# Stage E: a token-index buffer for the scatter, with earlier release of gathered tiles and a later wait on scatter completion

A Trainium2 kernel in raw Bass, reviewed for correctness before it was run.

## The reference

~~~python
import numpy as np
import jax
import jax.numpy as jnp
def _softmax(x, axis=-1):
    return jax.nn.softmax(x, axis=axis)
def _gelu(x):
    return jax.nn.gelu(x, approximate=True)
def _silu(x):
    return jax.nn.silu(x)
def _sigmoid(x):
    return jax.nn.sigmoid(x)
def _layernorm(x, axis=-1, eps=1e-5):
    m = jnp.mean(x, axis=axis, keepdims=True)
    v = jnp.var(x, axis=axis, keepdims=True)
    return (x - m) / jnp.sqrt(v + eps)
def _scatter_add(tgt, idx, src, axis=0):
    return tgt.at[idx].add(src)
def _segment_sum(src, seg, n):
    return jax.ops.segment_sum(src, seg, n)
kernel_name = 'mk_metaformer_d1_conv_nchw256_0f2dba'
def setup_inputs(seed: int = 0):
    np.random.seed(seed)
    _w = jnp.asarray
    def _rec_inputs():
        import jax
        import jax.numpy as jnp
        _gk = jax.random.key(seed)
        x = -0.0009896 + 1 * jax.random.normal(jax.random.fold_in(_gk, 1), (2, 256, 56, 56), jnp.float32)
        return x
    x = _rec_inputs()
    def _L0_conv_setup():
        import jax, jax.numpy as jnp
        import numpy as np
        K = 7
        NH = 8
        def _window_start(L, k):
            i = jnp.arange(L)
            return jnp.clip(i - k // 2, 0, L - k)
        key = jax.random.key(seed)
        ks = jax.random.split(key, 5)
        B, C, H, W = (2, 256, 56, 56)
        return {'x': jax.random.normal(ks[0], (B, C, H, W), dtype=jnp.float32), 'w_qkv': jax.random.normal(ks[1], (3 * C, C), dtype=jnp.float32) * 0.02, 'b_qkv': jnp.zeros((3 * C,), dtype=jnp.float32), 'rpb': jax.random.normal(ks[2], (NH, 2 * K - 1, 2 * K - 1), dtype=jnp.float32) * 0.02, 'w_proj': jax.random.normal(ks[3], (C, C), dtype=jnp.float32) * 0.02, 'b_proj': jnp.zeros((C,), dtype=jnp.float32)}
    _L0_conv_all = _L0_conv_setup()
    _L0_conv_in = {k: v for k, v in _L0_conv_all.items() if k in ('w_qkv', 'b_qkv', 'rpb', 'w_proj', 'b_proj', )}
    del _L0_conv_all
    def _L0_ffn_setup():
        import jax, jax.numpy as jnp
        import numpy as np
        TOP_K = 2
        key = jax.random.key(seed)
        ks = jax.random.split(key, 4)
        B, L, D, H, E = (8, 4096, 256, 1024, 8)
        s = 0.02
        return {'x': jax.random.normal(ks[0], (B, L, D), jnp.float32), 'Wg': jax.random.normal(ks[1], (D, E), jnp.float32) * s, 'bg': jnp.zeros((E,), jnp.float32), 'W1': jax.random.normal(ks[2], (E, D, H), jnp.float32) * s, 'b1': jnp.zeros((E, H), jnp.float32), 'W2': jax.random.normal(ks[3], (E, H, D), jnp.float32) * s, 'b2': jnp.zeros((E, D), jnp.float32)}
    _L0_ffn_all = _L0_ffn_setup()
    _L0_ffn_in = {k: v for k, v in _L0_ffn_all.items() if k in ('Wg', 'bg', 'W1', 'b1', 'W2', 'b2', )}
    del _L0_ffn_all
    return {
        "x": x,
        "L0_conv_w_qkv": _L0_conv_in["w_qkv"],
        "L0_conv_b_qkv": _L0_conv_in["b_qkv"],
        "L0_conv_rpb": _L0_conv_in["rpb"],
        "L0_conv_w_proj": _L0_conv_in["w_proj"],
        "L0_conv_b_proj": _L0_conv_in["b_proj"],
        "L0_ffn_Wg": _L0_ffn_in["Wg"],
        "L0_ffn_bg": _L0_ffn_in["bg"],
        "L0_ffn_W1": _L0_ffn_in["W1"],
        "L0_ffn_b1": _L0_ffn_in["b1"],
        "L0_ffn_W2": _L0_ffn_in["W2"],
        "L0_ffn_b2": _L0_ffn_in["b2"],
    }
def reference(x, L0_conv_w_qkv, L0_conv_b_qkv, L0_conv_rpb, L0_conv_w_proj, L0_conv_b_proj, L0_ffn_Wg, L0_ffn_bg, L0_ffn_W1, L0_ffn_b1, L0_ffn_W2, L0_ffn_b2):
    import jax
    import jax.numpy as jnp
    def _L0_conv_ref(x, w_qkv, b_qkv, rpb, w_proj, b_proj):
        import jax, jax.numpy as jnp
        import numpy as np
        K = 7
        NH = 8
        def _window_start(L, k):
            i = jnp.arange(L)
            return jnp.clip(i - k // 2, 0, L - k)
        B, C, H, W = x.shape
        d = C // NH
        scale = d ** (-0.5)
        xh = jnp.transpose(x, (0, 2, 3, 1))
        qkv = xh @ w_qkv.T + b_qkv
        qkv = qkv.reshape(B, H, W, 3, NH, d).transpose(3, 0, 4, 1, 2, 5)
        q = qkv[0] * scale
        k = qkv[1]
        v = qkv[2]
        sh = _window_start(H, K)
        sw = _window_start(W, K)
        ri = sh[:, None] + jnp.arange(K)[None, :]
        ci = sw[:, None] + jnp.arange(K)[None, :]
        kw = k[:, :, ri[:, :, None, None], ci[None, None, :, :], :]
        vw = v[:, :, ri[:, :, None, None], ci[None, None, :, :], :]
        attn = jnp.einsum('bnhwd,bnhiwjd->bnhwij', q, kw)
        bih = ri - jnp.arange(H)[:, None] + (K - 1)
        biw = ci - jnp.arange(W)[:, None] + (K - 1)
        bias = rpb[:, bih[:, :, None, None], biw[None, None, :, :]]
        bias = bias.transpose(0, 1, 3, 2, 4)
        attn = attn + bias[None]
        a = jax.nn.softmax(attn.reshape(B, NH, H, W, K * K), axis=-1)
        a = a.reshape(B, NH, H, W, K, K)
        out = jnp.einsum('bnhwij,bnhiwjd->bnhwd', a, vw)
        out = out.transpose(0, 2, 3, 1, 4).reshape(B, H, W, C)
        out = out @ w_proj.T + b_proj
        return jnp.transpose(out, (0, 3, 1, 2))
    def _L0_ffn_ref(x, Wg, bg, W1, b1, W2, b2):
        import jax, jax.numpy as jnp
        import numpy as np
        TOP_K = 2
        B, L, D = x.shape
        E = W1.shape[0]
        xf = x.reshape(-1, D)
        gate_logits = xf @ Wg + bg
        top_w, top_i = jax.lax.top_k(gate_logits, TOP_K)
        top_w = jax.nn.softmax(top_w, axis=-1)
        w_dense = jnp.sum(jax.nn.one_hot(top_i, E, dtype=xf.dtype) * top_w[..., None], axis=1)
        out = jnp.zeros_like(xf)
        for e in range(E):
            h = jax.nn.gelu(xf @ W1[e] + b1[e], approximate=False)
            out = out + w_dense[:, e:e + 1] * (h @ W2[e] + b2[e])
        return out.reshape(B, L, D)
    def _gn(v, G=32, eps=1e-5):
        B_, C_, H_, W_ = v.shape
        g = v.reshape(B_, G, C_ // G, H_, W_)
        m = jnp.mean(g, axis=(2, 3, 4), keepdims=True)
        s = jnp.var(g, axis=(2, 3, 4), keepdims=True)
        return ((g - m) / jnp.sqrt(s + eps)).reshape(v.shape)
    def _ln_c(v, eps=1e-6):
        m = jnp.mean(v, axis=1, keepdims=True)
        s = jnp.var(v, axis=1, keepdims=True)
        return (v - m) / jnp.sqrt(s + eps)
    def _ln_t(v, eps=1e-5):
        m = jnp.mean(v, axis=-1, keepdims=True)
        s = jnp.var(v, axis=-1, keepdims=True)
        return (v - m) / jnp.sqrt(s + eps)
    def _to_tokens(v):
        B_, C_, H_, W_ = v.shape
        return v.reshape(B_, C_, H_ * W_).transpose(0, 2, 1)
    def _from_tokens(t, like):
        B_, C_, H_, W_ = like.shape
        return t.transpose(0, 2, 1).reshape(B_, C_, H_, W_)
    x = x + _L0_conv_ref(_ln_c(x), L0_conv_w_qkv, L0_conv_b_qkv, L0_conv_rpb, L0_conv_w_proj, L0_conv_b_proj)
    t = _to_tokens(x)
    t = t + _L0_ffn_ref(_ln_t(t), L0_ffn_Wg, L0_ffn_bg, L0_ffn_W1, L0_ffn_b1, L0_ffn_W2, L0_ffn_b2)
    x = _from_tokens(t, x)
    return x
_drawn_inputs = setup_inputs
def setup_inputs(seed=0):
    import zlib
    import numpy as np
    out = dict(_drawn_inputs(seed))
    spreads = {'L0_conv_b_qkv': (0.0, 0.1),
     'L0_conv_b_proj': (0.0, 0.1),
     'L0_ffn_bg': (0.0, 0.1),
     'L0_ffn_b1': (0.0, 0.307),
     'L0_ffn_b2': (0.0, 0.1)}
    factors = {'L0_conv_w_qkv': 3.096, 'L0_conv_rpb': 28.237}
    for name, (base, spread) in spreads.items():
        noise = np.random.default_rng([zlib.crc32(name.encode()), seed]).standard_normal(out[name].shape)
        drawn = base * np.exp(spread * noise) if base else spread * noise
        out[name] = jnp.asarray(drawn.astype(out[name].dtype))
    for name, factor in factors.items():
        out[name] = (out[name] * factor).astype(out[name].dtype)
    return out
~~~

## The kernel before

This version passed the check below.

Parts that the change does not touch are left out, as marked.

~~~python
import math
import concourse.bass as bass
from concourse import mybir
from contextlib import ExitStack
F32 = mybir.dt.float32
F16 = mybir.dt.float16
BF16 = mybir.dt.bfloat16
I32 = mybir.dt.int32
U32 = mybir.dt.uint32
ALU = mybir.AluOpType
ACT = mybir.ActivationFunctionType
AX = mybir.AxisListType
B, C, H, W = 2, 256, 56, 56
TOKENS = B * H * W
KC = C // 128
NH, HD, WIN = 8, 32, 7
HALF = WIN // 2
QR, QC = 8, 8
TQ = QR * QC
QT = 112
HP = NH // 2
VW = 4 * HD + 2
VROW = HP * VW
KR, KCOL = QR + WIN - 1, QC + WIN - 1
KEYS = KR * KCOL
BANDS = H // QR
COLS = W // QC
BAND = QR * W
GROUPS = TOKENS // BAND
TPG = BAND // QT
TILES = TOKENS // QT
KC_ROWS = KR // 2
CK = KC_ROWS * KCOL
MODC = 24
NEG = -30000.0
BIAS_R, BIAS_C = KR + HALF * 2, KCOL + HALF * 2
PAD_R, PAD_C = BIAS_R + QR - 1, BIAS_C + QC - 1
RPB = 2 * WIN - 1
E, FH = 8, 1024
HC = FH // 128
ST = 256
CHOICES = 2 * TOKENS
HT = ST // 2
NT = ((CHOICES + E * (HT - 1)) // HT + 1) // 2
PAIRS = E // 2
PAIR0 = NT - PAIRS - 3
CAP = TOKENS + ST
SPARE = 8 * ST
ROWS = E * CAP + SPARE
TAIL = C
ROW = TAIL + 1 + 2 * E
GPS, XS_RING = 4, 4
SIZES = [1, 2] + 11 * [GPS] + [2]
STEPS_C = len(SIZES)
WSCALE = 64.0
EW = KC * FH
WCH = EW // 2
MAXT = (TOKENS + ST - 1) // ST
# ... lines 59 to 62 left out
def attention_tiles(nc, c):
    def sb(name, shape, dt):
        return c.enter_context(nc.sbuf_tensor("h_" + name, shape, dt))
    def sem(name):
        return c.enter_context(nc.semaphore("h_" + name))
# ... lines 68 to 108 left out
def stage_a(nc, x, wqkv, bqk, brow, rpb, w1, ident, rpb_pad, rpb_cols, qk_hi, qk_lo, v_rows, bias, w1s, ht, q_mask, k_mask,
            ident16, bproj, op):
    with ExitStack() as c:
        def sb(name, shape, dt):
            return c.enter_context(nc.sbuf_tensor(name, shape, dt))
        def sem(name):
            return c.enter_context(nc.semaphore(name))
# ... lines 116 to 124 left out
        eps = sb("a_eps", [QT, 1], F32)
        xg = sb("a_x", [QT, 2, TPG, C], F32)
        xn = sb("a_xn", [QT, 2, TPG, C], F32)
        st6 = sb("a_st6", [QT, 2, TPG, 6], F32)
# ... lines 129 to 137 left out
        ps_t = c.enter_context(nc.psum_tensor("a_ps_t", [128, KC, 512], F32))
        ps_q = c.enter_context(nc.psum_tensor("a_ps_q", [128, 4, 512], F32))
        ps_v = c.enter_context(nc.psum_tensor("a_ps_v", [128, 2, 512], F32))
# ... lines 141 to 179 left out
        with nc.Block() as block:
            @block.sync
            def _(sp):
                def load(s, tok):
                    sp.dma_start(xg[:, s], x[bass.ds(tok, BAND), :].rearrange("(t p) c -> p t c", p=QT)
                                 ).then_inc(x_in[s], 16)
                def load_w1(s, e):
# ... lines 187 to 232 left out
            def _(dve):
# ... lines 234 to 238 left out
                def normalise(s):
                    dve.wait_ge(x_in[s], 16)
                    dve.sem_inc(x_in[s], -16)
                    for t in range(TPG):
                        last = dve.bn_stats(st6[:, s, t, :], xg[:, s, t, :])
                    last.then_inc(stat[s], 1)
                    dve.wait_ge(stat[s], 1)
# ... lines 246 to 248 left out
                def scale(s):
# ... lines 250 to 254 left out
                    for t in range(TPG):
                        last = dve.tensor_scalar(xn[:, s, t, :], xg[:, s, t, :], st2[:, s, t, 0:1], rs[:, s, t:t + 1],
                                                 ALU.subtract, ALU.mult)
                    last.then_inc(xn_ok[s], 1)
# ... lines 259 to 490 left out
def projection_rows(nc, c):
    def sb(name, shape, dt):
        return c.enter_context(nc.sbuf_tensor("p_" + name, shape, dt))
    return {
# ... lines 495 to 499 left out
        "b_ld": c.enter_context(nc.semaphore("p_b_ld")), "b_step": c.enter_context(nc.semaphore("p_b_step")),
    }
def opening(nc, c):
    def sb(name, shape, dt):
        return c.enter_context(nc.sbuf_tensor("o_" + name, shape, dt, side="right"))
    def sem(name):
        return c.enter_context(nc.semaphore("o_" + name))
    return {
# ... lines 508 to 512 left out
        "tri": sb("tri", [128, 2, 128], BF16),
        "tok": sb("tok", [128, TOKENS // 128], I32),
        "tc": sb("tiles", [1, T_CONSTS], F32),
        "a": sb("a", [128, 2, GPS, C], F32),
# ... lines 517 to 525 left out
def stage_b(nc, qk_hi, qk_lo, v_rows, bias, q_mask, k_mask, ident16, attn, x, wproj, wg, bg, ident, consts, tri,
            tok_no, tile_consts, op, ht):
    with ExitStack() as c:
        def sb(name, shape, dt):
            return c.enter_context(nc.sbuf_tensor(name, shape, dt))
        def sem(name):
            return c.enter_context(nc.semaphore(name))
        K2 = 2 * KEYS
        RING = 7
        LANES = 2 * TQ
        PVW = 2 * HD + 2
# ... lines 537 to 544 left out
        ps_s = c.enter_context(nc.psum_tensor("b_ps_s", [128, 4, 512], F32))
        ps_p = c.enter_context(nc.psum_tensor("b_ps_p", [128, 2, 1024], F16))
        ps_o = c.enter_context(nc.psum_tensor("b_ps_o", [128, 2, 512], F32))
# ... lines 548 to 566 left out
        TP = 2 * COLS
        SP_TILES = 2
        SPT = HP // 2
        SPS = COLS * SPT
        STEPS = TP * SPT
        CAST_LAG, T_LAG, EVAC_LAG, V_LAG = 2, 6, 5, 8
        NORM_LAG, FREE_LAG, STORE_LAG = 10, 11, 12
# ... lines 574 to 581 left out
        with nc.Block() as block:
# ... lines 583 to 778 left out
            def _(act):
# ... lines 780 to 789 left out
                def pair(r, r0, r0_next, first, last):
                    used = 0
                    for k in range(STEPS + (STORE_LAG + 2 if last else 0)):
# ... lines 793 to 809 left out
                        if ev is not None and ev < STEPS:
                            used += 1
                            act.wait_ge(t_ok, used)
                            act.copy(pt_sb[:, ev % 4, :, :].rearrange("p m q -> p (m q)").bitcast(I32),
                                     ps_p[0:CK, ev % 2, :].bitcast(I32)).then_inc(pt_ok, 1)
                    act.sem_inc(m_ok, -2 * STEPS)
                    act.sem_inc(t_ok, -used)
# ... lines 817 to 839 left out
def stage_c(nc, x, attn, w2, b1, b2, ident16, x1_out, slots_dram, spare, carry, w2s, keep, op):
    with ExitStack() as c:
        def sb(name, shape, dt):
            return c.enter_context(nc.sbuf_tensor(name, shape, dt))
        def sem(name):
            return c.enter_context(nc.semaphore(name))
# ... lines 846 to 848 left out
        xn = sb("c_xn", [128, 2, GPS, C], F32)
        xs = sb("c_xs", [128, XS_RING, GPS, ROW], I32)
        at = sb("c_at", [128, KC, GPS * 128], F32)
        xt = sb("c_xt", [128, KC, GPS * 128], F32)
# ... lines 853 to 860 left out
        row_f = sb("c_row_f", [128, 2 * GPS], F32)
        slot = sb("c_slot", [128, XS_RING, 2 * GPS], I32)
        w_in = sb("c_w_in", [128, 2, WCH], F32)
        n_t, cnt = keep["n_t"], keep["cnt"]
# ... lines 865 to 871 left out
        start = sb("c_start", [1, NT], F32)
        pad_no = sb("c_pad_no", [1, E], I32)
        expert_f = sb("c_expert_f", [1, NT], F32)
        ps_a = c.enter_context(nc.psum_tensor("c_ps_a", [128, KC, 512], F32))
        ps_p = c.enter_context(nc.psum_tensor("c_ps_p", [128, 2, 512], F32))
        ps_x = c.enter_context(nc.psum_tensor("c_ps_x", [128, KC, 512], F32))
        ps_g = c.enter_context(nc.psum_tensor("c_ps_g", [128, 512], F32))
        ps_r = c.enter_context(nc.psum_tensor("c_ps_r", [128, 512], F32))
# ... lines 880 to 925 left out
        with nc.Block() as block:
# ... lines 927 to 1084 left out
            def _(pool):
                def send(i):
# ... lines 1087 to 1089 left out
                    for b in range(2 * groups(i)):
                        pool.indirect_dma_start(out=slots_dram, out_offset=bass.IndirectOffsetOnAxis(
                            ap=slot[:, s, b:b + 1], axis=0), in_=xs[:, s, b // 2, :], in_offset=None).then_inc(sent[s], 16)
                for i in range(STEPS_C):
                    send(i)
# ... lines 1095 to 1097 left out
            def _(dve):
# ... lines 1099 to 1125 left out
                    dve.wait_ge(sd_ok, i + 1)
                    link(dve.reciprocal(rs[:, s, 0:n], sd[:, s, 0:n]))
                    dve.scalar_tensor_tensor(shift[:, s, 0:n], st2[:, s, 0:n, 0], -1.0, rs[:, s, 0:n], ALU.mult, ALU.mult
                                             ).then_inc(ab_ok, 1)
                def choose(i):
                    r, s, n = i % XS_RING, i % 2, groups(i)
                    if i == 0:
                        dve.wait_ge(k_in, 80)
                        link(dve.tensor_copy(carry[:, :], base))
                    dve.wait_ge(g_ok, i + 1)
                    if i >= XS_RING:
                        dve.wait_ge(sent[r], sent_before(i))
                    lg, top = xs_f[:, r, 0:n, TAIL + 1:TAIL + 1 + E], xs_f[:, r, 0:n, TAIL + 1 + E:ROW]
                    if n < GPS:
                        dve.memset(hot[:, s, 2 * n, :], 0.0)
                    link(dve.tensor_tensor(lg, ps_g[:, 0:n * E].rearrange("p (g e) -> p g e", g=n),
                                           b_g[:, :].rearrange("p (a e) -> p a e", a=1).to_broadcast([128, n, E]), ALU.add))
                    for g in range(n):
                        last = dve.max(top[:, g, :], lg[:, g, :])
                    link(last)
                    for g in range(n):
                        last = dve.max_index(top_i[:, g, :], top[:, g, :], lg[:, g, :])
                    link(last)
                    dve.tensor_tensor(hot[:, s, 0:2 * n, :].rearrange("p (g k) e -> p g k e", k=2),
                                      iota.rearrange("p (a b e) -> p a b e", a=1, b=1).to_broadcast([128, n, 2, E]),
                                      top_i[:, 0:n, 0:2].rearrange("p g (k a) -> p g k a", a=1).to_broadcast([128, n, 2, E]),
                                      ALU.is_equal).then_inc(hot_ok, 1)
                def place(i):
                    r, s, n = i % XS_RING, i % 2, 2 * groups(i)
                    dve.wait_ge(rank_ok, i + 1)
                    dve.tensor_tensor(pos[:, 0:n, :], ps_r[:, 0:n * E].rearrange("p (b e) -> p b e", e=E),
                                      carry[:, :].rearrange("p (a e) -> p a e", a=1).to_broadcast([128, n, E]), ALU.add)
                    link(dve.tensor_copy(xs[:, r, 0:n // 2, TAIL], tok_sb[:, begin(i):begin(i + 1)]))
                    dve.tensor_tensor(carry[:, :], ps_r[:, n * E:(n + 1) * E], carry[:, :], ALU.add).then_inc(pos_ok, 1)
                    link(dve.tensor_tensor(pos[:, 0:n, :], pos[:, 0:n, :], hot[:, s, 0:n, :], ALU.mult))
                    link(dve.tensor_reduce(row_f[:, 0:n], pos[:, 0:n, :], AX.X, ALU.add))
                    dve.tensor_copy(slot[:, r, 0:n], row_f[:, 0:n]).then_inc(row_ok, 1)
                def low_half(i):
                    r, n = i % XS_RING, groups(i)
                    dve.wait_ge(hi_ok, i + 1)
                    dve.tensor_tensor(xs16[:, r, 0:n, C:2 * C], xn[:, i % 2, 0:n], xs16[:, r, 0:n, 0:C], ALU.subtract
                                      ).then_inc(lo_ok, 1)
                def low_w2(p):
                    dve.wait_ge(w2_hi, p + 1)
                    dve.scalar_tensor_tensor(w2_part(1, p), w_in[:, p % 2], WSCALE, w2_part(0, p), ALU.mult, ALU.subtract
                                             ).then_inc(w2_free, 1)
                def tables():
                    dve.wait_ge(pos_ok, STEPS_C)
                    dve.tensor_copy(pad_no[:, :], carry[0:1, :]).then_inc(pad_ok, 1)
                    dve.memset(ones[:, :], 1.0)
                    dve.memset(n_end[:, 0:1], 0.0)
                    link(dve.tensor_tensor(cnt[:, :], carry[0:1, :], at_expert[:, 0:E], ALU.subtract))
                    link(dve.tensor_tensor(fill[:, :, :], cnt[:, :].rearrange("p (e a) -> p e a", a=1
                                                                              ).to_broadcast([1, E, MAXT]),
                                           full_at.rearrange("p (a n) -> p a n", a=1).to_broadcast([1, E, MAXT]), ALU.is_gt))
                    link(dve.tensor_reduce(n_t[:, :], fill[:, :, :], AX.X, ALU.add))
                    link(dve.tensor_tensor_scan(n_end[:, 1:E + 1], ones[:, :], n_t[:, :], 0.0, ALU.mult, ALU.add))
                    link(dve.scalar_tensor_tensor(first[:, :], n_end[:, :], -float(ST), at_expert, ALU.mult, ALU.add))
                    link(dve.tensor_tensor(past[:, :, :], tile_no.rearrange("p (t a) -> p t a", a=1).to_broadcast([1, NT, E]),
                                           n_end[:, 1:E + 1].rearrange("p (a e) -> p a e", a=1).to_broadcast([1, NT, E]),
                                           ALU.is_ge))
                    link(dve.tensor_reduce(expert_f[:, :], past[:, :, 0:E - 1], AX.X, ALU.add))
                    dve.tensor_copy(keep["tile_expert"][:, :], expert_f[:, :])
                    link(dve.tensor_tensor(jump[:, :], first[:, 1:E + 1], first[:, 0:E], ALU.subtract))
                    link(dve.tensor_tensor(move[:, :, :], past[:, :, :], jump[:, :].rearrange("p (a e) -> p a e", a=1
                                                                                            ).to_broadcast([1, NT, E]),
                                           ALU.mult))
                    link(dve.tensor_reduce(start[:, :], move[:, :, :], AX.X, ALU.add))
                    link(dve.scalar_tensor_tensor(keep["row_no"][:, :], tile_no, float(ST), start[:, :], ALU.mult, ALU.add))
                dve.memset(hot[:, :, :, :].rearrange("p s b e -> p (s b e)").bitcast(F32), 0.0).then_inc(ready, 1)
                for i in range(STEPS_C + 1):
                    if i < STEPS_C:
                        residual(i)
                        scales(i)
                    if i:
                        choose(i - 1)
                        low_half(i - 1)
                        place(i - 1)
                    if i < STEPS_C:
                        for p in parts[i]:
                            low_w2(p)
                tables()
def tables():
    import numpy as np
    p = np.arange(128)[:, None]
    route = [np.arange(E)[None] + 0 * p, CAP * np.arange(E)[None] + 0 * p]
    order = np.concatenate([np.arange(PAIR0), np.arange(NT - PAIRS, NT), np.arange(PAIR0, NT - PAIRS)])
    tiles = [CAP * np.arange(E + 1), order, ST * np.arange(MAXT) + HT, E - np.arange(E), HT * (np.arange(E) % 2)]
    tri = np.zeros((128, 2, 128), np.float32)
    tri[:, 0, :] = p < np.arange(128)[None]
    tri[:, 1, :] = 1
    spare = np.zeros((ST, ROW), np.int32)
    spare[:, TAIL] = TOKENS + np.arange(ST)
    tok_no = 128 * np.arange(TOKENS // 128)[None] + p
    return (np.concatenate(route, 1).astype(np.float32), np.concatenate(tiles)[None].astype(np.float32), tri,
            spare, tok_no.astype(np.int32))
C_CONSTS = 2 * E
T_CONSTS = E + 1 + NT + MAXT + 2 * E
def stage_e(nc, slots_dram, out, w1s, w2s, keep, tc, cf):
    with ExitStack() as c:
        def sb(name, shape, dt):
            return c.enter_context(nc.sbuf_tensor(name, shape, dt))
        def sem(name):
            return c.enter_context(nc.semaphore(name))
        U = 4
        LOOPED = NT // U * U - 2 * U
        assert LOOPED + 2 <= PAIR0
        halves = range(PAIR0, PAIR0 + PAIRS)
        id_e, b1_sb, b2_sb = keep["id"], keep["b1"], keep["b2"]
        tile_expert, row_no = keep["tile_expert"], keep["row_no"]
        xg = sb("e_xg", [128, U, 2, ROW], I32)
        xt = sb("e_xt", [128, 2, 2, 4, 128], F16)
        gf = sb("e_gf", [128, 4, ST], F32)
        g_hi = sb("e_g_hi", [128, 2, HC, ST], F16)
        g_lo = sb("e_g_lo", [128, 2, HC, ST], F16)
        y_f = sb("e_y_f", [128, 2, 2, C], F32)
        euler = sb("e_euler", [128, 2], F32)
        invert = sb("e_invert", [128, 2], F32)
        gap = sb("e_gap", [128, U, 2, 2], F32)
        ex = sb("e_ex", [128, 2], F32)
        gate = sb("e_gate", [128, U, 2], F32)
        y_sb = sb("e_y", [128, 2, 2, C], F32)
        rest = sb("e_rest", [1, E], F32)
        some = sb("e_some", [1, E], F32)
        count = sb("e_count", [1, E], F32)
        ones = sb("e_ones", [1, E], F32)
        begins = sb("e_begins", [1, E], F32)
        pick = sb("e_pick", [1, E, E], F32)
        pick_no = sb("e_pick_no", [1, 2, E, E], F32)
        half_no = sb("e_half_no", [1, 2, E], F32)
        taken = sb("e_taken", [1, E], F32)
        full_no = sb("e_full_no", [1, 2, E], F32)
        half_expert = sb("e_half_expert", [1, E], I32)
        half_row = sb("e_half_row", [1, E], I32)
        ps_x = c.enter_context(nc.psum_tensor("e_ps_x", [128, 2 * 4 * 128], F16))
        ps_h = c.enter_context(nc.psum_tensor("e_ps_h", [128, 4, 512], F32))
        ps_y = c.enter_context(nc.psum_tensor("e_ps_y", [128, 2, 512], F32))
        xg16 = xg[:, :, :, :].bitcast(F16)
        xg_f = xg[:, :, :, :].bitcast(F32)
        def result(ends, s, h):
            return ps_h[:, h, 0:C] if ends else ps_y[:, s, h * C:(h + 1) * C]
        xg_in = [sem(f"e_xg_in{i}") for i in range(U)]
        xg_free = sem("e_xg_free")
        x_tr = sem("e_x_tr")
        xt_ok = sem("e_xt_ok")
        h_ok = sem("e_h_ok")
        g_ok = sem("e_g_ok")
        gs_ok = sem("e_gs_ok")
        y_ok = sem("e_y_ok")
        yf_ok = sem("e_yf_ok")
        y_out = sem("e_y_out")
        y_free = sem("e_y_free")
        y_done = sem("e_y_done")
        gap_ok = sem("e_gap_ok")
        sum_ok = sem("e_sum_ok")
        pow_ok = sem("e_pow_ok")
        gate_ok = sem("e_gate_ok")
        table_step = sem("e_table_step")
        halves_ok = sem("e_halves_ok")
        with nc.Block() as block:
            @block.sync
            def _(sp):
                def load(j, n):
                    row = sp.value_load(row_no[0:1, bass.ds(n, 1)], min_val=0, max_val=ROWS - ST)
                    sp.dma_start(xg[:, j], slots_dram[bass.ds(row, ST), :].rearrange("(h p) c -> p h c", p=128)
                                 ).then_inc(xg_in[j], 16)
                for j in range(U):
                    load(j, j)
                with sp.Fori(0, LOOPED // U - 1) as i:
                    for j in range(U):
                        sp.wait_ge(xg_free, 1)
                        sp.sem_inc(xg_free, -1)
                        load(j, U * (i + 1) + j)
                sp.wait_ge(halves_ok, 2)
                for n in range(LOOPED, NT):
                    sp.wait_ge(xg_free, 1)
                    sp.sem_inc(xg_free, -1)
                    if n not in halves:
                        load(n % U, n)
                        continue
                    for h in range(2):
                        u = 2 * (n - PAIR0) + h
                        row = sp.value_load(half_row[0:1, u:u + 1], min_val=0, max_val=ROWS - HT)
                        sp.dma_start(xg[:, n % U, h], slots_dram[bass.ds(row, HT), :]).then_inc(xg_in[n % U], 16)
            @block.gpsimd
            def _(pool):
                def weigh(j):
                    pool.wait_ge(gap_ok, 1)
                    pool.sem_inc(gap_ok, -1)
                    pool.tensor_tensor(ex[:, :], gap[:, j, :, 0], gap[:, j, :, 1], ALU.add).then_inc(sum_ok, 1)
                    pool.wait_ge(sum_ok, 1)
                    pool.sem_inc(sum_ok, -1)
                    pool.tensor_tensor(ex[:, :], euler[:, :], ex[:, :], ALU.pow).then_inc(pow_ok, 1)
                    pool.wait_ge(pow_ok, 1)
                    pool.sem_inc(pow_ok, -1)
                    pool.tensor_scalar(ex[:, :], ex[:, :], 1.0, None, ALU.add).then_inc(sum_ok, 1)
                    pool.wait_ge(sum_ok, 1)
                    pool.sem_inc(sum_ok, -1)
                    pool.tensor_tensor(gate[:, j, :], ex[:, :], invert[:, :], ALU.pow).then_inc(gate_ok, 1)
                    pool.wait_ge(gate_ok, 1)
                    pool.sem_inc(gate_ok, -1)
                def landed(n):
                    pool.wait_ge(y_done, 32 * n)
                    pool.sem_inc(xg_free, 1)
                def scatter(j, h):
                    pool.indirect_dma_start(out=out, out_offset=bass.IndirectOffsetOnAxis(
                        ap=xg[:, j, h, TAIL:TAIL + 1], axis=0), in_=y_sb[:, j % 2, h, :], in_offset=None,
                        compute_op=ALU.add).then_inc(y_done, 16)
                def send(j, n, apart=False):
                    s = j % 2
                    pool.wait_ge(yf_ok, 1)
                    pool.sem_inc(yf_ok, -1)
                    for h in range(2):
                        last = pool.tensor_scalar(y_sb[:, s, h, :], y_f[:, s, h, :], gate[:, j, h:h + 1], None, ALU.mult)
                    last.then_inc(y_out, 1)
                    pool.wait_ge(y_out, 1)
                    pool.sem_inc(y_out, -1)
                    pool.sem_inc(y_free, 1)
                    for h in range(2):
                        if h and apart:
                            pool.wait_ge(y_done, 32 * n + 16)
                        scatter(j, h)
                def send_by_halves(j, n):
                    for h in range(2):
                        pool.wait_ge(yf_ok, h + 1)
                        pool.tensor_scalar(y_sb[:, j % 2, h, :], y_f[:, j % 2, h, :], gate[:, j, h:h + 1], None, ALU.mult
                                           ).then_inc(y_out, 1)
                        pool.wait_ge(y_out, h + 1)
                        if h == 0:
                            pool.wait_ge(y_done, 32 * n)
                        scatter(j, h)
                pool.memset(euler[:, :], math.e)
                pool.memset(invert[:, :], -1.0).then_inc(gate_ok, 1)
                pool.wait_ge(gate_ok, 1)
                pool.sem_inc(gate_ok, -1)
                weigh(0)
                weigh(1)
                for j in range(U):
                    if j:
                        landed(j)
                    weigh((j + 2) % U)
                    send(j, j)
                with pool.Fori(1, LOOPED // U) as i:
                    for j in range(U):
                        landed(U * i + j)
                        weigh((j + 2) % U)
                        send(j, U * i + j)
                for n in range(LOOPED, NT):
                    if n + 1 < NT:
                        landed(n)
                    if n + 2 < NT:
                        weigh((n + 2) % U)
                    if n + 1 < NT:
                        send(n % U, n, n in halves)
                    else:
                        send_by_halves(n % U, n)
                pool.wait_ge(y_done, 32 * NT)
            @block.tensor
            def _(pe):
                def turn(m):
                    landed = 32 if m in halves else 16
                    pe.wait_ge(xg_in[m % U], landed)
                    pe.sem_inc(xg_in[m % U], -landed)
                    for h in range(2):
                        for q in range(4):
                            last = pe.transpose(ps_x[:, (4 * h + q) * 128:(4 * h + q + 1) * 128],
                                                xg16[:, m % U, h, q * 128:(q + 1) * 128], id_e[:, :])
                    last.then_inc(x_tr, 1)
                def up(m, e, first):
                    s = m % 2
                    pe.wait_ge(xt_ok, 1)
                    pe.sem_inc(xt_ok, -1)
                    for hc in range(HC):
                        if not first or hc >= 4:
                            pe.wait_ge(gs_ok, hc - 3 + (0 if first else HC))
                        n = 0
                        for k in range(KC):
                            for w, p in ((0, 0), (0, 1), (1, 0)):
                                a = k * FH + hc * 128
                                mm = pe.matmul(ps_h[:, hc % 4, 0:ST],
                                               w1s[:, bass.ds(e, 1), w, a:a + 128].rearrange("p a n -> p (a n)"),
                                               xt[:, s, :, 2 * p + k, :], start=n == 0, stop=n == 3 * KC - 1)
                                n += 1
                        mm.then_inc(h_ok, 1)
                    if not first:
                        pe.sem_inc(gs_ok, -HC)
                def down(m, s, experts, first=0, last=6 * HC):
                    for i in range(first, last):
                        h, n = i // (3 * HC), i % (3 * HC)
                        hc, (g, w) = n // 3, ((g_hi, 0), (g_hi, 1), (g_lo, 0))[n % 3]
                        a = hc * C
                        mm = pe.matmul(result(m == NT - 1, s, h), g[:, s, hc, h * 128:(h + 1) * 128],
                                       w2s[:, bass.ds(experts[h], 1), w, a:a + C].rearrange("p a n -> p (a n)"),
                                       start=n == 0, stop=n == 3 * HC - 1)
                        if n == 3 * HC - 1 and (h or m == NT - 1):
                            mm.then_inc(y_ok, 1)
                def up_halves(m, experts, now):
                    s = m % 2
                    pe.wait_ge(xt_ok, 1)
                    pe.sem_inc(xt_ok, -1)
                    pe.wait_ge(gs_ok, HC)
                    for hc in range(HC):
                        if hc >= 4:
                            pe.wait_ge(gs_ok, hc - 3 + HC)
                        for h, e in enumerate(experts):
                            n = 0
                            for k in range(KC):
                                for w, p in ((0, 0), (0, 1), (1, 0)):
                                    a = k * FH + hc * 128
                                    mm = pe.matmul(ps_h[:, hc % 4, h * HT:(h + 1) * HT],
                                                   w1s[:, bass.ds(e, 1), w, a:a + 128].rearrange("p a n -> p (a n)"),
                                                   xt[:, s, h, 2 * p + k, :], start=n == 0, stop=n == 3 * KC - 1)
                                    n += 1
                        mm.then_inc(h_ok, 1)
                        down(m - 1, (m - 1) % 2, now, 6 * hc, 6 * hc + 6)
                        if hc == 3:
                            turn(m + 1)
                    pe.sem_inc(gs_ok, -HC)
                def expert(n):
                    return pe.value_load(tile_expert[0:1, bass.ds(n, 1)], min_val=0, max_val=E - 1)
                def expert_of_half(u):
                    return pe.value_load(half_expert[0:1, u:u + 1], min_val=0, max_val=E - 1)
                turn(0)
                up(0, expert(0), True)
                turn(1)
                with pe.Fori(0, LOOPED // U) as i:
                    e = expert(U * i)
                    for j in range(U):
                        after = expert(U * i + j + 1)
                        up(j + 1, after, False)
                        turn(j + 2)
                        down(None, j % 2, (e, e))
                        e = after
                e = expert(LOOPED)
                now = (e, e)
                pe.wait_ge(halves_ok, 2)
                for n in range(LOOPED, NT):
                    if n + 1 == NT:
                        pe.wait_ge(gs_ok, HC)
                        down(n, n % 2, now)
                    elif n + 1 in halves:
                        u = 2 * (n + 1 - PAIR0)
                        after = (expert_of_half(u), expert_of_half(u + 1))
                        up_halves(n + 1, after, now)
                        now = after
                    else:
                        e = expert(n + 1)
                        up(n + 1, e, False)
                        if n + 2 < NT:
                            turn(n + 2)
                        down(n, n % 2, now)
                        now = (e, e)
            @block.scalar
            def _(act):
                for n in range(NT):
                    if n in halves:
                        if n == PAIR0:
                            act.wait_ge(halves_ok, 2)
                        u = 2 * (n - PAIR0)
                        experts = [act.value_load(half_expert[0:1, u + h:u + h + 1], min_val=0, max_val=E - 1) for h in range(2)]
                        for hc in range(HC):
                            act.wait_ge(h_ok, n * HC + hc + 1)
                            for h, e in enumerate(experts):
                                lanes = slice(h * HT, (h + 1) * HT)
                                for dst in (g_hi[:, n % 2, hc, lanes], gf[:, hc % 4, lanes]):
                                    last = act.activation(dst, ps_h[:, hc % 4, lanes], ACT.Gelu,
                                                          bias=b1_sb[:, bass.ds(e * HC + hc, 1)], scale=1.0 / WSCALE)
                            last.then_inc(g_ok, 1)
                        continue
                    e = act.value_load(tile_expert[0:1, n:n + 1], min_val=0, max_val=E - 1)
# ... lines 1496 to 1502 left out
            def _(dve):
                def link(ins, n):
                    ins.then_inc(table_step, 1)
                    dve.wait_ge(table_step, n)
                def row8(ap):
                    return ap.rearrange("p (a e) -> p a e", a=1)
                def column8(ap):
                    return ap.rearrange("p (e a) -> p e a", a=1)
                def half_tables():
                    at_expert = tc[0:1, 0:E]
# ... lines 1513 to 1537 left out
                def take_x(m, n, apart=False):
# ... lines 1539 to 1546 left out
                    dve.sem_inc(x_tr, -1)
                    dve.tensor_copy(xt[:, s].rearrange("p h q n -> p (h q n)").bitcast(I32), ps_x[:, :].bitcast(I32)
                                    ).then_inc(xt_ok, 1)
                    for h in range(2):
                        last = dve.tensor_scalar(gap[:, j, h, :], xg_f[:, j, h, TAIL + 1 + E:TAIL + 3 + E],
                                                 xg_f[:, j, h, bass.ds(experts[h] + (TAIL + 1), 1)], 80.0, ALU.subtract, ALU.min)
                    last.then_inc(gap_ok, 1)
                def split(s, first=0, last=HC):
# ... lines 1555 to 1637 left out
def program(nc, t, out):
    def scratch(name, shape, dt):
        return nc.dram_tensor(name, shape, dt, kind="Internal").ap()
# ... lines 1641 to 1645 left out
    attn = scratch("attn", [TOKENS, C], F32)
    slots = scratch("slots", [ROWS, ROW], I32)
    with ExitStack() as c:
        w1s = c.enter_context(nc.sbuf_tensor("w1s", [128, E, 2, EW], F16))
        op = projection_rows(nc, c)
        with ExitStack() as d:
            bias = d.enter_context(nc.sbuf_tensor("bias", [2 * TQ, HP, BIAS_R, BIAS_C], F32))
# ... lines 1653 to 1658 left out
        w2s = c.enter_context(nc.sbuf_tensor("w2s", [128, E, 2, EW], F16))
        carry = c.enter_context(nc.sbuf_tensor("carry", [128, E], F32))
        keep = {n: c.enter_context(nc.sbuf_tensor(f"keep_{n}", shape, dt)) for n, shape, dt in (
            ("id", [128, 128], F16), ("b1", [128, E * HC], F32), ("b2", [128, E, C], F32),
            ("tile_expert", [1, NT], I32), ("row_no", [1, NT], I32), ("n_t", [1, E], F32), ("cnt", [1, E], F32))}
        stage_c(nc, t["x_tiles"], attn, t["w2"], t["b1"], t["b2"], t["ident16"], out, slots, t["spare"], carry, w2s, keep, op)
        stage_e(nc, slots, out, w1s, w2s, keep, op["tc"], op["cf"])
def kernel(**inputs):
# ... lines 1667 to 1702 left out
    t = {n[3:]: nc.dram_tensor(n, a.shape, mybir.dt.from_np(a.dtype), kind="ExternalInput").ap()
         for n, a in arrays.items()}
    out = nc.dram_tensor("out", [TOKENS + ST, C], F32, kind="ExternalOutput").ap()
# ... lines 1706 to 1710 left out
~~~

## The change

The gathered tile `xg` was held until the scatter reading its token column had landed. The change copies that column into a small four-slot buffer, `token`, inside `weigh`, and gives the `xg` slot back to the loader as soon as the copy completes. The scatter takes its offsets from `token`. The wait for the preceding tile's scatter moves to just before the next scatter is issued, so gate arithmetic and output scaling overlap the DMA in flight.

~~~diff
--- before.py
+++ after.py
@@ -1242,8 +1242,9 @@
         euler = sb("e_euler", [128, 2], F32)
         invert = sb("e_invert", [128, 2], F32)
         gap = sb("e_gap", [128, U, 2, 2], F32)
         ex = sb("e_ex", [128, 2], F32)
+        token = sb("e_token", [128, U, 2], I32)
         gate = sb("e_gate", [128, U, 2], F32)
         y_sb = sb("e_y", [128, 2, 2, C], F32)
         rest = sb("e_rest", [1, E], F32)
         some = sb("e_some", [1, E], F32)
@@ -1311,8 +1312,9 @@
             def _(pool):
                 def weigh(j):
                     pool.wait_ge(gap_ok, 1)
                     pool.sem_inc(gap_ok, -1)
+                    pool.tensor_copy(token[:, j, :], xg[:, j, :, TAIL]).then_inc(xg_free, 1)
                     pool.tensor_tensor(ex[:, :], gap[:, j, :, 0], gap[:, j, :, 1], ALU.add).then_inc(sum_ok, 1)
                     pool.wait_ge(sum_ok, 1)
                     pool.sem_inc(sum_ok, -1)
                     pool.tensor_tensor(ex[:, :], euler[:, :], ex[:, :], ALU.pow).then_inc(pow_ok, 1)
@@ -1323,14 +1325,11 @@
                     pool.sem_inc(sum_ok, -1)
                     pool.tensor_tensor(gate[:, j, :], ex[:, :], invert[:, :], ALU.pow).then_inc(gate_ok, 1)
                     pool.wait_ge(gate_ok, 1)
                     pool.sem_inc(gate_ok, -1)
-                def landed(n):
-                    pool.wait_ge(y_done, 32 * n)
-                    pool.sem_inc(xg_free, 1)
                 def scatter(j, h):
                     pool.indirect_dma_start(out=out, out_offset=bass.IndirectOffsetOnAxis(
-                        ap=xg[:, j, h, TAIL:TAIL + 1], axis=0), in_=y_sb[:, j % 2, h, :], in_offset=None,
+                        ap=token[:, j, h:h + 1], axis=0), in_=y_sb[:, j % 2, h, :], in_offset=None,
                         compute_op=ALU.add).then_inc(y_done, 16)
                 def send(j, n, apart=False):
                     s = j % 2
                     pool.wait_ge(yf_ok, 1)
@@ -1340,8 +1339,9 @@
                     last.then_inc(y_out, 1)
                     pool.wait_ge(y_out, 1)
                     pool.sem_inc(y_out, -1)
                     pool.sem_inc(y_free, 1)
+                    pool.wait_ge(y_done, 32 * n)
                     for h in range(2):
                         if h and apart:
                             pool.wait_ge(y_done, 32 * n + 16)
                         scatter(j, h)
@@ -1360,20 +1360,15 @@
                 pool.sem_inc(gate_ok, -1)
                 weigh(0)
                 weigh(1)
                 for j in range(U):
-                    if j:
-                        landed(j)
                     weigh((j + 2) % U)
                     send(j, j)
                 with pool.Fori(1, LOOPED // U) as i:
                     for j in range(U):
-                        landed(U * i + j)
                         weigh((j + 2) % U)
                         send(j, U * i + j)
                 for n in range(LOOPED, NT):
-                    if n + 1 < NT:
-                        landed(n)
                     if n + 2 < NT:
                         weigh((n + 2) % U)
                     if n + 1 < NT:
                         send(n % U, n, n in halves)
~~~

## The check

The check is the build for the chip, then a run in the instruction-level simulator with its race detector on. The run must end, and the outputs must be finite and agree with the reference within bounds. The ways it can end:

A. it passes
B. a data race: two accesses to the same memory (SBUF, PSUM or DRAM) that nothing orders, a PSUM bank conflict among them
C. a semaphore race: a wait that different increments can meet, or an increment or clear that is not ordered with a wait and can change what the wait sees
D. deadlock or hang: instructions wait on each other for ever, whether the build finds the cycle, the simulator stops, or the run times out
E. NaN or inf turns up in an output or on the way
F. wrong values: finite, but they differ from the reference by more than the check allows
G. a read of memory that was never written or still holds another tile's data, or an access out of bounds
H. the build refuses the kernel: no space, an operand or instruction that the hardware rules do not allow, or a check of the builder such as low-precision accumulation
I. the chip stops the program with an error

## The review, before the run

Constants: TOKENS = 6272, NT = 53, U = 4, LOOPED = 44, PAIR0 = 46.

**`xg` reuse.** The loader for tile n+4 needs n+1 credits, the last from `weigh(n)`.
- PE reads finish before `x_tr`. DVE reads `xg_f` after that and signals `gap_ok`. Pool waits for `gap_ok`, copies, and only then increments `xg_free`.
- All visible readers of tile n therefore precede the refill.
- PE subtracts from `xg_in` before its transposes, so that semaphore is also settled before the next load.

**`xg_free` counts.** 53 calls of `weigh` give 53 increments against 40 + 9 = 49 waits. Four are left over; the old code left two. The producers are all in order on Pool, and only SP subtracts.

**`token`.**
- Write to scatter: the copy precedes several Pool instructions whose semaphores Pool waits on. The existing `y_sb` writes rely on the same in-order completion.
- Reuse: at step n, `weigh(n+2)` overwrites the slot of tile n-2. `send(n-1)` has already passed `pool.wait_ge(y_done, 32 * n)` with n-1, so the scatters of tiles 0..n-2 have landed. Safe.

**`y_sb`.** `send(n)` rewrites slot n % 2 before its own `y_done` wait. Tile n-2 landed under the wait in `send(n-1)`. Safe.

**Accumulation into `out`.**
- The wait for 32·n still precedes the first scatter of tile n, so read-modify-writes of different tiles stay apart.
- `apart` and `send_by_halves` keep their waits.
- `wait_ge(y_done, 0)` for tile 0 is trivially met.

**Progress.** Every removed wait was a restriction. `weigh(n+2)` needs the load of n+2, which needs only `weigh(n-2)`. No cycle appears.

**Shapes, dtypes, space.** `xg[:, j, :, TAIL]` is `[128, 2]` int32 into int32. Token numbers are below 6528, so the copy is exact. The new buffer is 32 bytes per partition.

**`gap`, the least trusted place.** `gap` also has four slots, written by DVE in `take_x` and read by Pool in `weigh`. Nothing visible in `take_x` waits for a free `gap` slot. Formerly its protection was `xg_free`: loading tile 4 needed `landed(1)`, which followed `weigh(0)`.

The credit now hangs on `pool.tensor_copy(token[:, j, :], xg[:, j, :, TAIL]).then_inc(xg_free, 1)`. The next instruction is the `gap` read, `pool.tensor_tensor(ex[:, :], gap[:, j, :, 0], gap[:, j, :, 1], ALU.add)`. The credit therefore says nothing about that read.

The other Pool-to-DVE path is `y_free`.
- `send(n-1)` follows `weigh(n+1)` on Pool. If DVE fills `y_f(n+1)` after that credit and before `take_x(n+4)`, the `gap` read of tile n is covered from n = 1 onward.
- For n = 0 this path looks absent. `y_f` has two slots, so tiles 0 and 1 need no credit. The first real credit, from `send(0)`, is needed for `y_f(2)`.
- PE runs `up(3)`, `turn(4)`, `down(2)`, so DVE most naturally runs `take_x(4)` before it evacuates tile 2.

The chain into DVE's write of `gap[:, 0]` for tile 4 is then copy of tile 0, `xg_free`, SP load, `xg_in`, `turn(4)`, `x_tr`. Pool's `gap` read of tile 0 is not on it. SP waits only for the first credit, which the copy of tile 0 raises, so it gains no later Pool progress from it.

In time the read wins easily: the Trainium skill's "DMA: Bandwidth & Descriptors" page puts about 2 µs of fixed cost on the load. Values would stay right. A detector that asks for ordering rather than luck would still report the pair. The DVE main loop is left out of the listing. A `y_free` wait before `take_x(4)` would close the gap, which is the main reason for doubt.

Chances: A 34%, B 54%, C 5%, D 2%, E 1%, F 1%, G 1%, H 1%, I 1%.

Forecast: B.

## The result

The version failed with a data race.

~~~text
RaceCondition: Single-core race (core 0)
WRITE(e_gap) without proper synchronization with prior op READ(e_gap) which is Pool instruction #365, but this WRITE is only synchronized with Pool instructions through #364.
Prior Instruction I-8701 :  PL TensorTensor out=[dt.float32@e_ex_set:[[2, 128], [1, 2]]] in=[dt.float32@e_gap_set:[[16, 128], [2, 2]], dt.float32@e_gap_set+1:[[16, 128], [2, 2]]] op=AluOpType.add  update:S[e_sum_ok]++1
Current Instruction I-19898 : DVE TensorScalarPtr out=[dt.float32@e_gap_set:[[16, 128], [1, 2]]] in=[dt.float32@e_xg_set+265:[[2184, 128], [1, 2]], dt.float32@e_xg_set:R[DVE_tmp_19903][[2184, 128], [1, 1]], 80] op0=AluOpType.subtract reverse0=False op1=AluOpType.min reverse1=False apply_transpose=False is_tensor_scalar_addr=False is_scalar_tensor_tensor=False is_tensor_tensor_scan=False negate_second_output=False 
~~~

## The repair

A later version passed the same check. Against the failing version:

~~~diff
--- before.py
+++ after.py
@@ -1307,20 +1307,20 @@
                     for h in range(2):
                         u = 2 * (n - PAIR0) + h
                         row = sp.value_load(half_row[0:1, u:u + 1], min_val=0, max_val=ROWS - HT)
                         sp.dma_start(xg[:, n % U, h], slots_dram[bass.ds(row, HT), :]).then_inc(xg_in[n % U], 16)
             @block.gpsimd
             def _(pool):
                 def weigh(j):
                     pool.wait_ge(gap_ok, 1)
                     pool.sem_inc(gap_ok, -1)
+                    pool.tensor_tensor(ex[:, :], gap[:, j, :, 0], gap[:, j, :, 1], ALU.add).then_inc(sum_ok, 1)
                     pool.tensor_copy(token[:, j, :], xg[:, j, :, TAIL]).then_inc(xg_free, 1)
-                    pool.tensor_tensor(ex[:, :], gap[:, j, :, 0], gap[:, j, :, 1], ALU.add).then_inc(sum_ok, 1)
                     pool.wait_ge(sum_ok, 1)
                     pool.sem_inc(sum_ok, -1)
                     pool.tensor_tensor(ex[:, :], euler[:, :], ex[:, :], ALU.pow).then_inc(pow_ok, 1)
                     pool.wait_ge(pow_ok, 1)
                     pool.sem_inc(pow_ok, -1)
                     pool.tensor_scalar(ex[:, :], ex[:, :], 1.0, None, ALU.add).then_inc(sum_ok, 1)
                     pool.wait_ge(sum_ok, 1)
                     pool.sem_inc(sum_ok, -1)
                     pool.tensor_tensor(gate[:, j, :], ex[:, :], invert[:, :], ALU.pow).then_inc(gate_ok, 1)
@@ -1333,20 +1333,21 @@
                 def send(j, n, apart=False):
                     s = j % 2
                     pool.wait_ge(yf_ok, 1)
                     pool.sem_inc(yf_ok, -1)
                     for h in range(2):
                         last = pool.tensor_scalar(y_sb[:, s, h, :], y_f[:, s, h, :], gate[:, j, h:h + 1], None, ALU.mult)
                     last.then_inc(y_out, 1)
                     pool.wait_ge(y_out, 1)
                     pool.sem_inc(y_out, -1)
+                    if n is not None:
+                        pool.wait_ge(y_done, 32 * n)
                     pool.sem_inc(y_free, 1)
-                    pool.wait_ge(y_done, 32 * n)
                     for h in range(2):
                         if h and apart:
                             pool.wait_ge(y_done, 32 * n + 16)
                         scatter(j, h)
                 def send_by_halves(j, n):
                     for h in range(2):
                         pool.wait_ge(yf_ok, h + 1)
                         pool.tensor_scalar(y_sb[:, j % 2, h, :], y_f[:, j % 2, h, :], gate[:, j, h:h + 1], None, ALU.mult
                                            ).then_inc(y_out, 1)
@@ -1356,19 +1357,19 @@
                         scatter(j, h)
                 pool.memset(euler[:, :], math.e)
                 pool.memset(invert[:, :], -1.0).then_inc(gate_ok, 1)
                 pool.wait_ge(gate_ok, 1)
                 pool.sem_inc(gate_ok, -1)
                 weigh(0)
                 weigh(1)
                 for j in range(U):
                     weigh((j + 2) % U)
-                    send(j, j)
+                    send(j, j if j else None)
                 with pool.Fori(1, LOOPED // U) as i:
                     for j in range(U):
                         weigh((j + 2) % U)
                         send(j, U * i + j)
                 for n in range(LOOPED, NT):
                     if n + 2 < NT:
                         weigh((n + 2) % U)
                     if n + 1 < NT:
                         send(n % U, n, n in halves)
~~~

## Which parts matter

Each of these was run through the same check:

- only the part of the repair at lines 1316 to 1317 (from `pool.tensor_copy(token[:, j, :], xg[:, j, :, TAIL]).then_inc(xg_free, `) of the failing version: passed the check
- only the part of the repair at lines 1342 to 1343 (from `pool.sem_inc(y_free, 1)`) of the failing version: failed with a data race, as before

## Why

**The fault.** The change moved the credit that releases an `xg` slot ahead of the read of another buffer with the same number of slots. In `weigh` the order became:

- `pool.tensor_copy(token[:, j, :], xg[:, j, :, TAIL]).then_inc(xg_free, 1)`
- `pool.tensor_tensor(ex[:, :], gap[:, j, :, 0], gap[:, j, :, 1], ALU.add).then_inc(sum_ok, 1)`

`gap` is `[128, U, 2, 2]` with U = 4. DVE writes a slot in `take_x`, and Pool reads it in the second line above. `gap_ok` tells Pool that a slot is full. No visible semaphore tells DVE that a slot is empty again, so `xg_free` had been serving for that indirectly.

**The counting.** SP loads tiles 0 to 3 without a credit. The credit from tile n then pays for the load of tile n+4, which uses the same slot of `xg` and of `gap`. The chain is: copy of tile n, `xg_free`, SP load, `xg_in`, PE `turn`, `x_tr`, then DVE's write of `gap` for tile n+4. Pool's `gap` read of tile n comes after the head of that chain and is not on it.

Before the change, `landed` raised the credit after a wait on `y_done`. The credit that let tile 4 load came from `landed(1)`, which stood after the whole of `weigh(0)`, including its waits on `sum_ok` and `gate_ok`. The read was therefore covered.

**The message.** The prior operation is a Pool add with `update:S[e_sum_ok]++1`. It reads `e_gap_set` at offsets 0 and 1 with step 2, which is `gap[:, 0, :, 0]` and `gap[:, 0, :, 1]`. The current operation is a DVE instruction writing two elements at offset 0, which is `gap[:, 0, 0, :]`. Its input `e_xg_set+265` is column TAIL + 1 + E = 256 + 1 + 8 of slot 0, so it is the `tensor_scalar` in `take_x`.

The write is ordered only through Pool #364, and the read is #365. That fits the copy, which is the instruction directly before the read and carries the credit. The message does not print #364.

**The repair.** The two swapped lines in `weigh` put the `gap` read first and the copy with `xg_free` after it. That part alone passed the check. The credit now completes after the read, so the same chain orders the next write of the slot. This is a real ordering. On the Trainium skill's page "GPSIMD Engine Reference", each Q7 core starts an instruction only after finishing its own share of the one before, and an instruction completes when all eight cores are done. Completion of the copy therefore implies that every core has finished the read.

Moving `pool.wait_ge(y_done, 32 * n)` in front of `pool.sem_inc(y_free, 1)` has nothing to do with this fault. Run alone, it still failed with a data race. The `None` argument for the first tile belongs with that move. It was not run alone, and the swap passes without it.

**Not settled.** The message names slot 0, not the trip. The review's argument points to tile 0 and tile 4, but the DVE main loop is left out, so which later trips are covered by `y_free` cannot be confirmed. Only one report is printed, so nothing shows whether other slots would also be reported.

## On a chip

Harm on a chip is unlikely but not excluded: nothing orders the write after the read, and an overtaken read would give a wrong gate without any error. Between them lie a DMA, PE transposes and a DVE copy, and the Trainium skill's page "DMA: Bandwidth & Descriptors" gives about 2 µs of fixed cost for one DMA, while the read is the next Pool instruction. This rests on that page and the code; the failing version was not run on a chip.

## The review in hindsight

The forecast was right, and so was the cause. The deciding step was to ask, for a buffer the diff merely sits beside, what had been protecting it: "Formerly its protection was `xg_free`: loading tile 4 needed `landed(1)`, which followed `weigh(0)`." It then placed the new credit one instruction ahead of the `gap` read and followed the chain from the copy to DVE's write. The tool's pair, with the write ordered through #364 and the read at #365, is what that step predicts.

The review also kept apart two questions that are easily merged: whether the read would win in time, and whether anything orders it. It chose the race on the second.

Its narrowing to tile 0, with later tiles covered through `y_free`, was conditional on DVE code left out of the listing, and the message neither confirms nor refutes it. No real flaw shows.

## What to carry to other kernels

When a change moves the release of a buffer earlier, list every buffer whose reuse hung on the old release, not only the one being released. A buffer with a "full" semaphore but no "free" semaphore, and with the same slot count as its neighbour, is a likely passenger. Check that the credit is raised by a completion that comes after the completion of the last read of each such buffer: here, swapping two adjacent lines decided between failing and passing. A long transfer between credit and overwrite does not satisfy the race detector.
